# Layer 1 rewritten as one hand-ordered generator that overlaps round 0 and layer 2, with early constants moved to the right-hand pool and more small slots

A Trainium2 kernel in Tile, reviewed for correctness before it was run.

## The reference

~~~python
import numpy as np
import jax
import jax.numpy as jnp
def _softmax(x, axis=-1):
    return jax.nn.softmax(x, axis=axis)
def _gelu(x):
    return jax.nn.gelu(x, approximate=True)
def _silu(x):
    return jax.nn.silu(x)
def _sigmoid(x):
    return jax.nn.sigmoid(x)
def _layernorm(x, axis=-1, eps=1e-5):
    m = jnp.mean(x, axis=axis, keepdims=True)
    v = jnp.var(x, axis=axis, keepdims=True)
    return (x - m) / jnp.sqrt(v + eps)
def _scatter_add(tgt, idx, src, axis=0):
    return tgt.at[idx].add(src)
def _segment_sum(src, seg, n):
    return jax.ops.segment_sum(src, seg, n)
kernel_name = 'mk_adj_preln_d4_adj_128_4bd874'
def setup_inputs(seed: int = 0):
    np.random.seed(seed)
    _w = jnp.asarray
    def _rec_inputs():
        import jax
        import jax.numpy as jnp
        _gk = jax.random.key(seed)
        x = -0.000125 + 0.9999 * jax.random.normal(jax.random.fold_in(_gk, 1), (32, 512, 128), jnp.float32)
        _a = jax.random.bernoulli(jax.random.fold_in(_gk, 2), 0.0625, (512, 512))
        _a = jnp.logical_or(_a, jnp.swapaxes(_a, -1, -2))
        _a = jnp.logical_or(_a, jnp.eye(512, dtype=bool))
        _af = _a.astype(jnp.float32)
        _af = _af * jax.random.uniform(jax.random.fold_in(_gk, 3), (512, 512), jnp.float32, 0.05, 0.999837)
        adj = _af
        return x, adj
    x, adj = _rec_inputs()
    def _L0_gnn_setup():
        import jax, jax.numpy as jnp
        import numpy as np
        NEG = -9000000000000000.0
        key = jax.random.key(seed)
        k1, k2, k3, k4 = jax.random.split(key, 4)
        B, N, F_in, F_out, MAX_E = (16384, 16, 128, 128, 256)
        inp = jax.random.normal(k1, (B, N, F_in), dtype=jnp.float32)
        adj = jax.random.uniform(k2, (N, N), dtype=jnp.float32)
        limit = 1.414 * np.sqrt(6.0 / (F_in + F_out))
        W = jax.random.uniform(k3, (2, F_in, F_out), dtype=jnp.float32, minval=-limit, maxval=limit)
        e = jnp.ones((1, MAX_E), dtype=jnp.float32)
        stdv = 1.0 / np.sqrt(F_out)
        bias = jax.random.uniform(k4, (F_out,), dtype=jnp.float32, minval=-stdv, maxval=stdv)
        return {'input': inp, 'adj': adj, 'W': W, 'e': e, 'bias': bias}
    _L0_gnn_all = _L0_gnn_setup()
    _L0_gnn_in = {k: v for k, v in _L0_gnn_all.items() if k in ('W', 'e', 'bias', )}
    del _L0_gnn_all
    def _L1_gnn_setup():
        import jax, jax.numpy as jnp
        import numpy as np
        B, N, F_IN, F_OUT, ORDERS = (32, 2048, 128, 128, 2)
        NUM_MATRICES = 2 * ORDERS + 1
        def _cheb_hops(x0, A, orders):
            hops = []
            x1 = jnp.einsum('bnf,nw->bwf', x0, A)
            hops.append(x1)
            xk_1, xk_2 = (x1, x0)
            for _ in range(2, orders + 1):
                x2 = 2.0 * jnp.einsum('bnf,nw->bwf', xk_1, A) - xk_2
                hops.append(x2)
                xk_1, xk_2 = (x2, xk_1)
            return hops
        key = jax.random.key(seed)
        k1, k2, k3, k4, k5 = jax.random.split(key, 5)
        X = jax.random.normal(k1, (B, N, F_IN), dtype=jnp.float32)
        A1 = jax.random.uniform(k2, (N, N), dtype=jnp.float32) * (2.0 / N)
        A2 = jax.random.uniform(k3, (N, N), dtype=jnp.float32) * (2.0 / N)
        stdv = 1.0 / np.sqrt(F_OUT)
        Theta1 = jax.random.uniform(k4, (F_IN * NUM_MATRICES, F_OUT), dtype=jnp.float32, minval=-stdv, maxval=stdv)
        bias = jax.random.uniform(k5, (F_OUT,), dtype=jnp.float32, minval=-stdv, maxval=stdv)
        return {'X': X, 'A1': A1, 'A2': A2, 'Theta1': Theta1, 'bias': bias}
    _L1_gnn_all = _L1_gnn_setup()
    _L1_gnn_in = {k: v for k, v in _L1_gnn_all.items() if k in ('Theta1', 'bias', )}
    del _L1_gnn_all
    def _L2_gnn_setup():
        import jax, jax.numpy as jnp
        import numpy as np
        N, D, B = (8192, 128, 2)
        key = jax.random.key(seed)
        ks = jax.random.split(key, 9)
        H = jax.random.normal(ks[0], (B, N, D), dtype=jnp.float32)
        A = jax.random.uniform(ks[1], (N, N), dtype=jnp.float32)
        coeff = jax.random.uniform(ks[2], (N, N), dtype=jnp.float32) / N
        s_d = 1.0 / np.sqrt(D)
        s_2d = 1.0 / np.sqrt(2 * D)
        psi_w = jax.random.normal(ks[3], (D, D), dtype=jnp.float32) * s_d
        psi_b = jnp.zeros((D,), dtype=jnp.float32)
        phi1_w = jax.random.normal(ks[4], (2 * D, D), dtype=jnp.float32) * s_2d
        phi1_b = jnp.zeros((D,), dtype=jnp.float32)
        phi2_w = jax.random.normal(ks[5], (D, D), dtype=jnp.float32) * s_d
        phi2_b = jnp.zeros((D,), dtype=jnp.float32)
        return {'H': H, 'A': A, 'coeff': coeff, 'psi_w': psi_w, 'psi_b': psi_b, 'phi1_w': phi1_w, 'phi1_b': phi1_b, 'phi2_w': phi2_w, 'phi2_b': phi2_b}
    _L2_gnn_all = _L2_gnn_setup()
    _L2_gnn_in = {k: v for k, v in _L2_gnn_all.items() if k in ('psi_w', 'psi_b', 'phi1_w', 'phi1_b', 'phi2_w', 'phi2_b', )}
    del _L2_gnn_all
    def _L3_gnn_setup():
        import jax, jax.numpy as jnp
        import numpy as np
        B, N, D = (4, 8192, 128)
        key = jax.random.key(seed)
        kx, ka, kq, kk, kv = jax.random.split(key, 5)
        x = jax.random.normal(kx, (B, N, D), dtype=jnp.float32)
        mask = (jax.random.uniform(ka, (N, N)) < 0.05).astype(jnp.float32)
        A_shape = jnp.clip(mask + jnp.eye(N, dtype=jnp.float32), 0.0, 1.0)
        q = jax.random.normal(kq, (D, D), dtype=jnp.float32)
        k = jax.random.normal(kk, (D, D), dtype=jnp.float32)
        v = jax.random.normal(kv, (D, D), dtype=jnp.float32)
        return {'x': x, 'A_shape': A_shape, 'q': q, 'k': k, 'v': v}
    _L3_gnn_all = _L3_gnn_setup()
    _L3_gnn_in = {k: v for k, v in _L3_gnn_all.items() if k in ('q', 'k', 'v', )}
    del _L3_gnn_all
    return {
        "x": x,
        "adj": adj,
        "L0_gnn_W": _L0_gnn_in["W"],
        "L0_gnn_e": _L0_gnn_in["e"],
        "L0_gnn_bias": _L0_gnn_in["bias"],
        "L1_gnn_Theta1": _L1_gnn_in["Theta1"],
        "L1_gnn_bias": _L1_gnn_in["bias"],
        "L2_gnn_psi_w": _L2_gnn_in["psi_w"],
        "L2_gnn_psi_b": _L2_gnn_in["psi_b"],
        "L2_gnn_phi1_w": _L2_gnn_in["phi1_w"],
        "L2_gnn_phi1_b": _L2_gnn_in["phi1_b"],
        "L2_gnn_phi2_w": _L2_gnn_in["phi2_w"],
        "L2_gnn_phi2_b": _L2_gnn_in["phi2_b"],
        "L3_gnn_q": _L3_gnn_in["q"],
        "L3_gnn_k": _L3_gnn_in["k"],
        "L3_gnn_v": _L3_gnn_in["v"],
    }
def reference(x, adj, L0_gnn_W, L0_gnn_e, L0_gnn_bias, L1_gnn_Theta1, L1_gnn_bias, L2_gnn_psi_w, L2_gnn_psi_b, L2_gnn_phi1_w, L2_gnn_phi1_b, L2_gnn_phi2_w, L2_gnn_phi2_b, L3_gnn_q, L3_gnn_k, L3_gnn_v):
    import jax
    import jax.numpy as jnp
    def _L0_gnn_ref(input, adj, W, e, bias):
        import jax, jax.numpy as jnp
        import numpy as np
        NEG = -9000000000000000.0
        h0 = jnp.einsum('bnf,fg->bng', input, W[0])
        h1 = jnp.einsum('bnf,fg->bng', input, W[1])
        m = adj > 0
        idx = jnp.cumsum(m.reshape(-1).astype(jnp.int32)) - 1
        vals = e[0][idx].reshape(adj.shape)
        A = jnp.where(m, vals, jnp.float32(NEG))
        A = jax.nn.softmax(A, axis=1)
        M = jnp.eye(adj.shape[0], dtype=A.dtype)
        out = jnp.einsum('ij,bjg->big', A * M, h0) + jnp.einsum('ij,bjg->big', A * (1.0 - M), h1)
        return out + bias[None, None, :]
    def _L1_gnn_ref(X, A1, A2, Theta1, bias):
        import jax, jax.numpy as jnp
        import numpy as np
        B, N, F_IN, F_OUT, ORDERS = (32, 2048, 128, 128, 2)
        NUM_MATRICES = 2 * ORDERS + 1
        def _cheb_hops(x0, A, orders):
            hops = []
            x1 = jnp.einsum('bnf,nw->bwf', x0, A)
            hops.append(x1)
            xk_1, xk_2 = (x1, x0)
            for _ in range(2, orders + 1):
                x2 = 2.0 * jnp.einsum('bnf,nw->bwf', xk_1, A) - xk_2
                hops.append(x2)
                xk_1, xk_2 = (x2, xk_1)
            return hops
        xs = [X] + _cheb_hops(X, A1, ORDERS) + _cheb_hops(X, A2, ORDERS)
        x = jnp.stack(xs, axis=2)
        b, n = (X.shape[0], X.shape[1])
        x = x.reshape(b, n, -1)
        out = jax.nn.relu(x @ Theta1 + bias)
        return out
    def _L2_gnn_ref(H, A, coeff, psi_w, psi_b, phi1_w, phi1_b, phi2_w, phi2_b):
        import jax, jax.numpy as jnp
        import numpy as np
        N, D, B = (8192, 128, 2)
        weights = coeff * A
        features = jax.nn.relu(jnp.einsum('bnd,de->bne', H, psi_w) + psi_b)
        messages = jnp.einsum('nm,bnd->bmd', weights, features)
        phi_in = jnp.concatenate((messages, H), axis=-1)
        h = jax.nn.relu(jnp.einsum('bnk,kd->bnd', phi_in, phi1_w) + phi1_b)
        return jnp.einsum('bnd,de->bne', h, phi2_w) + phi2_b
    def _L3_gnn_ref(x, A_shape, q, k, v):
        import jax, jax.numpy as jnp
        import numpy as np
        B, N, D = (4, 8192, 128)
        input_dimension = x.shape[-1]
        Q = x @ q
        K = x @ k
        A = jnp.einsum('bnd,bmd->bnm', Q, K)
        A = A / jnp.sqrt(jnp.float32(input_dimension))
        A = jnp.tanh(A / 8.0) * 8.0
        A = jnp.exp(A) * A_shape
        A = A / jnp.sum(A, axis=-1, keepdims=True)
        out = A @ x @ v
        return out
    h = jnp.maximum(_layernorm(x, axis=-1), 0.0)
    x = x + _L0_gnn_ref(h, adj, L0_gnn_W, L0_gnn_e, L0_gnn_bias)
    h = jnp.maximum(_layernorm(x, axis=-1), 0.0)
    x = x + _L1_gnn_ref(h, adj, adj, L1_gnn_Theta1, L1_gnn_bias)
    h = jnp.maximum(_layernorm(x, axis=-1), 0.0)
    x = x + _L2_gnn_ref(h, adj, adj, L2_gnn_psi_w, L2_gnn_psi_b, L2_gnn_phi1_w, L2_gnn_phi1_b, L2_gnn_phi2_w, L2_gnn_phi2_b)
    h = jnp.maximum(_layernorm(x, axis=-1), 0.0)
    x = x + _L3_gnn_ref(h, adj, L3_gnn_q, L3_gnn_k, L3_gnn_v)
    return x
~~~

## The kernel before

This version passed the check below.

Parts that the change does not touch are left out, as marked.

~~~python
import math
from contextlib import ExitStack
import concourse.bass as bass
import concourse.tile as tile
from concourse import mybir
from concourse.masks import make_identity
from concourse._compat import with_exitstack
F32 = mybir.dt.float32
F32R = mybir.dt.float32r
F16 = mybir.dt.float16
BF16 = mybir.dt.bfloat16
AF = mybir.ActivationFunctionType
OP = mybir.AluOpType
AX = mybir.AxisListType
P = 128
QR = 32
NQR = P // QR
NEG = 9000000000000000.0
PARTS = ("high", "low", "mid")
EPS = 1e-5
LOW = 4096.0
DOWN = 1.0 - 1.0 / 8192.0
UP = 1.0 + 1.0 / 4096.0
@with_exitstack
def kernel_body(
    ctx: ExitStack,
    tc: tile.TileContext,
    x: bass.AP,
    adj: bass.AP,
    w_l0: bass.AP,
    e_l0: bass.AP,
    bias_l0: bass.AP,
    theta: bass.AP,
    bias_l1: bass.AP,
# ... lines 35 to 39 left out
    phi2_b: bass.AP,
    q_w: bass.AP,
    k_w: bass.AP,
    v_w: bass.AP,
    out: bass.AP,
):
    nc = tc.nc
    B, N, D = x.shape
    NT = N // P
    NE = e_l0.shape[1]
    NK = NE // P
    NQ = B // 2
    const = ctx.enter_context(tc.tile_pool(name="const", bufs=1))
    xpool = ctx.enter_context(tc.tile_pool(name="xpool", bufs=NQ // 4))
    stats = ctx.enter_context(tc.tile_pool(name="stats", bufs=NQ + 2))
    psum = ctx.enter_context(tc.tile_pool(name="psum", bufs=8, space=bass.MemoryType.PSUM))
    work = ctx.enter_context(tc.tile_pool(name="work", bufs=4))
    early_scope = ExitStack()
    region0 = early_scope.enter_context(tc.tile_pool(name="early", bufs=2, side="right"))
    bounce = ctx.enter_context(tc.tile_pool(name="bounce", bufs=4, space=bass.MemoryType.DRAM))
    def bank(name):
        return psum.tile([P, 512], F32, tag="bank", name=name)
    def tiles(ap):
        return ap.rearrange("p (t f) -> p t f", f=D)
    def blk(t):
        return slice(t * P, (t + 1) * P)
    def square_tile(name):
        return region0.tile([P, NT, N], F32, tag="square", name=name, bufs=2)
    def matrix_tile(name, dtype=F32):
        return const.tile([P, NT, N], dtype, tag="matrix", name=name, bufs=3)
    def wide_tile(name, dtype=F32):
        return after.tile([P, 4, N], dtype, tag="wide", name=name, bufs=6)
    def small_tile(name, dtype=F32):
        return after.tile([P, N], dtype, tag="small", name=name, bufs=11)
    def crossed(ap):
        return ap.rearrange("p (a b c) -> p b a c", a=NT, b=NQR)
    def split(ap):
        return ap.rearrange("p (a b c) -> p a b c", a=NT, b=NQR)
    def load_crossed(dst, src):
        for b in range(NQR):
            tc.keep_in_program_order(
                nc.sync.dma_start(dst[:, b, :], src.rearrange("(a b c) w -> b a c w", a=NT, c=QR)[b]))
    adj_s = matrix_tile("adj_s")
    adj_r = adj.rearrange("(t p) j -> p t j", p=P)
    for t in range(NT):
        (nc.scalar if t % 2 else nc.sync).dma_start(adj_s[:, t, :], adj_r[:, t, :])
    xq, xt = [], []
    def x_tile(pool, bufs):
        x = pool.tile([P, 2, 2, NT, D], F32, tag="x", name=f"x_{len(xq)}", bufs=bufs)
        xq.append(x)
        xt.extend([x[:, 0], x[:, 1]])
    for _ in range(NQ // 4):
        x_tile(xpool, NQ // 4)
    def load_x(b):
        return nc.sync.dma_start(xt[b // 2][:, b % 2], x[b].rearrange("(t p) f -> p t f", p=P))
    def load_rows(ap, name):
        o = ap.shape[0] // P
        w = const.tile([P, o, ap.shape[1]], F32, name=name)
        nc.sync.dma_start(w, ap.rearrange("(o f) g -> f o g", f=P))
        return w
    def load_bcast(ap, name):
        w = const.tile([P, D], F32, name=name)
        nc.sync.dma_start(w, bass.AP(tensor=ap.tensor, offset=ap.offset, ap=[[0, P], [1, D]]))
        return w
    def spread(w, n):
        return w[:, None, :].to_broadcast([P, n, D])
    for b in range(2):
        load_x(b)
    qw = load_rows(q_w, "qw")[:, 0, :]
    kw = load_rows(k_w, "kw")[:, 0, :]
    ecol = const.tile([P, NK], F32, name="ecol")
    nc.sync.dma_start(ecol, e_l0.rearrange("o (k p) -> p (o k)", p=P))
    elast = const.tile([P, 1], F32, name="elast")
    nc.sync.dma_start(elast, bass.AP(tensor=e_l0.tensor, offset=e_l0.offset + NE - 1, ap=[[0, P], [1, 1]]))
    for b in range(2, 4):
        load_x(b)
    w0 = const.tile([P, 2, D], F32, name="w0")
    nc.sync.dma_start(w0, w_l0.rearrange("o f g -> f o g"))
    b0 = load_bcast(bias_l0, "b0")
    for b in range(4, B // 2):
        load_x(b)
    th = load_rows(theta, "th")
    b1 = load_bcast(bias_l1, "b1")
    psi = load_rows(psi_w, "psi")[:, 0, :]
    psib = load_bcast(psi_b, "psib")
    phi1 = load_rows(phi1_w, "phi1")
    phi1b = const.tile([P, 1], F32, name="phi1b")
    nc.sync.dma_start(phi1b, phi1_b.rearrange("(p o) -> p o", o=1))
    phi2 = load_rows(phi2_w, "phi2")[:, 0, :]
    phi2b = load_bcast(phi2_b, "phi2b")
    vw = load_rows(v_w, "vw")[:, 0, :]
    last = ctx.enter_context(tc.tile_pool(name="last", bufs=1))
    prep_scope = ExitStack()
    prep = prep_scope.enter_context(tc.tile_pool(name="prep", bufs=1))
    by_source = tc.manual_schedule(engines={mybir.EngineType.PE, mybir.EngineType.DVE,
                                            mybir.EngineType.Activation, mybir.EngineType.Pool})
    by_source.__enter__()
    cols = prep.tile([P, N], F16, name="cols")
    nc.gpsimd.iota(cols, pattern=[[1, N]], base=0, channel_multiplier=0,
                   allow_small_or_imprecise_dtypes=True)
    rows = prep.tile([P, NT], F32, name="rows")
    nc.gpsimd.iota(rows, pattern=[[P, NT]], base=0, channel_multiplier=1,
                   allow_small_or_imprecise_dtypes=True)
    ident = const.tile([P, P], F32, name="ident")
    make_identity(nc, ident)
    eps = const.tile([P, 1], F32, name="eps")
    nc.vector.memset(eps, EPS)
    nc.scalar.activation(prep.tile([P, 1], F32, name="powers"), eps, AF.Exp)
    minus_half = const.tile([P, NT, 2], F32, name="minus_half")
    nc.vector.memset(minus_half, -0.5)
    ones = const.tile([P, P], F32, name="ones")
    nc.vector.memset(ones, 1.0)
    known = prep.tile([P, NT, 2], F16, name="known")
    nc.vector.tensor_copy(known[:, :, 1], rows)
    upto = prep.tile([P, NT, N], F16, name="upto")
    for t in range(NT):
        nc.vector.tensor_scalar(upto[:, t, :], cols, rows[:, t : t + 1], None, OP.is_ge)
    shift, scale = {}, {}
    def ln_stats(q):
        for _ in stats_steps(q):
            pass
    def early_stats(q, whole):
        st = stats.tile([P, NT, 2, 3], F32, tag="bn", name=f"bn_{q}", bufs=4)
        sd = stats.tile([P, NT, 2], F32, tag="sd", name=f"sd_{q}", bufs=4)
        rs = stats.tile([P, NT, 2], F32, tag="rs", name=f"rs_{q}")
        sh = stats.tile([P, NT, 2], F32, tag="sh", name=f"sh_{q}")
        shift[q] = sh.rearrange("p k e -> p (k e)")
        scale[q] = rs.rearrange("p k e -> p (k e)")
        for b in range(2):
            for k in range(2 * b, 2 * b + 2):
# ... lines 170 to 172 left out
            if whole and b == 0:
                yield
                continue
            half = slice(0 if whole else 2 * b, 2 * b + 2)
            nc.gpsimd.tensor_scalar(sd[:, half], st[:, half, :, 2], 1.0 / D, EPS, OP.mult, OP.add)
            nc.gpsimd.tensor_scalar(sh[:, half], st[:, half, :, 1], -1.0, None, OP.mult)
            nc.gpsimd.tensor_tensor(rs[:, half], sd[:, half], minus_half[:, half], OP.pow)
            nc.gpsimd.tensor_mul(sh[:, half], sh[:, half], rs[:, half])
            yield
    def stats_steps(q):
        st = stats.tile([P, NT, 2, 3], F32, tag="bn", name=f"bn_{q}", bufs=4)
# ... lines 184 to 188 left out
        sd = stats.tile([P, NT, 2], F32, tag="sd", name=f"sd_{q}", bufs=4)
        rs = stats.tile([P, NT, 2], F32, tag="rs", name=f"rs_{q}")
        sh = stats.tile([P, NT, 2], F32, tag="sh", name=f"sh_{q}")
        nc.scalar.activation(sd, st[:, :, :, 2], AF.Sqrt, bias=eps, scale=1.0 / D)
        yield
        nc.vector.reciprocal(rs, sd)
        nc.vector.scalar_tensor_tensor(sh, st[:, :, :, 1], -1.0, rs, OP.mult, OP.mult)
        shift[q] = sh.rearrange("p k e -> p (k e)")
        scale[q] = rs.rearrange("p k e -> p (k e)")
    def normed_tile(q):
        return work.tile([P, 2, NT, D], F32, tag="h", name=f"h_{q}", bufs=3)
    def normed_steps(q, h):
        for b in range(2):
            for t in range(NT):
                i = b * NT + t
                nc.scalar.activation(h[:, b, t, :], xt[q][:, b, t, :], AF.Relu,
                                     bias=shift[q][:, i : i + 1], scale=scale[q][:, i : i + 1])
                yield
    def normed(q):
        h = normed_tile(q)
        for _ in normed_steps(q, h):
            pass
        return h
    def feature_major(name):
        return work.tile([P, NQR, 2, P], F32, tag="hT", name=name, bufs=4)
    def pe_steps(h, name, hT, copy=nc.scalar.copy):
        ps = [bank(f"p_{name}_{b}") for b in range(2)]
        for b in range(2):
            for t in range(NT):
                nc.tensor.transpose(ps[b][:, blk(t)], h[:, b, t, :], ident)
        yield
        for b, p in enumerate(ps):
            (copy[b] if isinstance(copy, tuple) else copy)(
                hT[:, :, b, :].rearrange("p b (a c) -> p b a c", c=QR), crossed(p))
            yield
    def transposed(h, name):
        done = {}
        for _ in turn_steps(h, name, done):
            pass
        return done[name]
    def turn_steps(h, name, done):
        hb = late.tile([P, NQR, 2, NT, QR], F32, tag="hb", name=f"hb_{name}", bufs=2)
        for b in range(2):
            nc.vector.transpose(hb[:, :, b].rearrange("p j t r -> p t j r"),
                                h[:, b].rearrange("p t (j c) -> p t j c", c=QR))
            yield
        d = bounce.tile([NQR, QR, NQR, 2 * P], F32, tag="d", name=f"d_{name}")
        hT = feature_major(name)
        held = tc.keep_in_program_order if name.startswith("hT0") else lambda step: step
        for i in range(NQR):
            held(nc.sync.dma_start(d[:, :, i, :].rearrange("j c e -> c j e"),
                                   hb[i * QR : (i + 1) * QR].rearrange("c j b t r -> c j (b t r)")))
        held(nc.sync.dma_start(hT.rearrange("p i b n -> p (i b n)"), d.rearrange("j c i e -> (j c) (i e)")))
        done[name] = hT
    H = N // 2
# ... lines 244 to 247 left out
    def att_sums():
        a11, a12 = attT[:, 0:2, 0:H], attT[:, 2:4, 0:H]
        a21, a22 = attT[:, 0:2, H:N], attT[:, 2:4, H:N]
        extra = region0.tile([P, 3, 2, H], F32, tag="sums", name="sums_att", bufs=1)
        s1, s2, s4 = extra[:, 0], extra[:, 1], extra[:, 2]
        sums["att"] = {1: a11, 2: a12, 3: s4, 4: a22, 5: s1, 6: s2, 7: a21}
        yield
        for out, p, bank_of, half, first in ((s1, a21, 2, 1, False), (s2, s1, 0, 0, False),
                                             (a21, a21, 0, 0, True), (s4, s2, 2, 0, True)):
            for k in range(2):
                b = pt[bank_of + k][:, half * H : half * H + H]
                if out is s1:
                    nc.vector.tensor_add(out[:, k], b, p[:, k])
                elif first:
                    nc.vector.tensor_sub(out[:, k], b, p[:, k])
                else:
                    nc.vector.tensor_sub(out[:, k], p[:, k], b)
            yield
    def right_steps(half, name, engs, right):
        b11, b12, b21, b22 = half(0, 0), half(0, 1), half(1, 0), half(1, 1)
        t = [region0.tile([P, 2, 2, D], F32, tag="rt", name=f"rt_{name}_{i}", bufs=6) for i in range(4)]
# ... lines 269 to 272 left out
    ORDER = ((1, "a", True), (6, "c", True), (5, "d", True), (7, "c", False), (2, "a", False),
             (4, "c", False), (3, "d", False))
    ORDER0 = (ORDER[0], ORDER[4]) + ORDER[1:4] + ORDER[5:]
    def products(name, form, left, right, evict, order=ORDER, on=lambda k, p: p):
        banks = {}
        for k, g, first in order:
# ... lines 279 to 282 left out
            yield
    def by_token(p, a, b, first):
        for i in range(2):
            for k in range(2):
# ... lines 287 to 289 left out
    def u_tile(name):
        return region0.tile([P, 2, H], F32, tag="u", name=f"u_{name}", bufs=3)
    def mixed_parts(name, left, right, dst):
        p = bank(f"p_{name}")
        for part in range(3):
# ... lines 295 to 298 left out
    def three(name):
        return [small_tile(f"{part}_{name}", F32R) for part in PARTS]
    def moving_parts(x, high, low, mid):
        nc.scalar.activation(high, x, AF.Copy, scale=DOWN)
        nc.gpsimd.tensor_sub(low, x, high.bitcast(F32))
        nc.vector.scalar_tensor_tensor(mid, x, 1.0 / UP, high.bitcast(F32), OP.mult, OP.subtract)
    def scaled_parts(x_low, high, low, mid):
        nc.scalar.activation(high, x_low, AF.Copy, scale=DOWN / LOW)
        nc.vector.scalar_tensor_tensor(low, high.bitcast(F32), -LOW, x_low, OP.mult, OP.add)
        nc.gpsimd.tensor_sub(mid, high.bitcast(F32), low.bitcast(F32))
    def fixed_parts(x, high, low, mid):
        nc.scalar.activation(high, x, AF.Copy, scale=DOWN)
        nc.gpsimd.tensor_sub(x, x, high.bitcast(F32))
        nc.scalar.activation(low, x, AF.Copy, scale=LOW)
        nc.gpsimd.tensor_sub(mid, high.bitcast(F32), low.bitcast(F32))
    def at(hT, b):
        return lambda t: hT[:, t, b, :]
    def columns(xT):
        return lambda t: xT[:, blk(t)]
    def projected(name, *terms):
        p = bank(name)
        for t in range(NT):
# ... lines 321 to 324 left out
    def quad_tile(name):
        return region0.tile([P, 2, 2 * N], F32, tag="quad", name=name, bufs=2)
# ... lines 327 to 353 left out
    adjT_d = bounce.tile([N, N], F32, tag="adjT", name="adjT_d", bufs=1)
    def turn_adj():
        ab = last.tile([P, N // QR, NT, QR], F32, tag="x", name="adj_squares")
# ... lines 357 to 368 left out
    m = prep.tile([P, NT, N], F16, name="m")
    rc = prep.tile([P, NT], F32, name="rc")
    att = square_tile("att")
    ident16 = prep.tile([P, P], F16, name="ident16")
# ... lines 373 to 378 left out
    rch = prep.tile([P, NT], F16, name="rch")
# ... lines 380 to 388 left out
    qkT = prep.tile([P, 2, D], F32, name="qkT")
# ... lines 390 to 396 left out
    qk = const.tile([P, D], F32, name="qk")
# ... lines 398 to 401 left out
    incl = prep.tile([P, NT], F32, name="incl")
    nc.vector.tensor_copy(incl, pi[:, :NT])
    before = prep.tile([P, NT], F32, name="before")
# ... lines 405 to 407 left out
    elastn = prep.tile([P, 1], F32, name="elastn")
    nc.gpsimd.tensor_scalar(elastn, elast, -1.0, None, OP.mult)
    ecoln = prep.tile([P, NK], F32, name="ecoln")
    nc.gpsimd.tensor_scalar(ecoln, ecol, -1.0, None, OP.mult)
    parts = []
    for i in range(3):
        eh = prep.tile([P, NK], BF16, name=f"eh_{i}")
        nc.gpsimd.tensor_copy(eh, ecoln)
        part = prep.tile([P, NK], F32, name=f"part_{i}")
# ... lines 417 to 424 left out
    of_row = prep.tile([P, NT, NE], F16, name="of_row")
    pg = [bank(f"p_row_{i}").rearrange("p (j k) -> p j k", j=2) for i in range(NT // 2)]
    for t in range(NT):
        s = prep.tile([P, NE], F16, tag="lt", name=f"lt_{t}", bufs=2)
# ... lines 429 to 440 left out
    pgs = prep.tile([P, NT, NE], F16, name="pgs")
    nc.scalar.copy(pgs[:, 0:2, :], pg[0])
    nc.vector.tensor_copy(pgs[:, 2:4, :], pg[1])
    row_of = prep.tile([P, NK], F32, name="row_of")
    nc.vector.tensor_copy(row_of, pb[:, :, 1])
    rest = prep.tile([P, NK], F32, name="rest")
# ... lines 447 to 462 left out
    col_of = prep.tile([P, NK], F32, name="col_of")
    at_row = prep.tile([P, NK, N], BF16, name="at_row")
    at_col = prep.tile([P, NK, N], BF16, name="at_col")
    at_part = prep.tile([P, 3, NK, N], BF16, name="at_part")
    us = [prep.tile([P, N], F32, tag="u", name=f"u_{t}", bufs=NT) for t in range(NT)]
    next(early[1])
    for kk in range(NK):
        s = prep.tile([P, N], F16, tag="scr", name=f"scr_c{kk}", bufs=2)
# ... lines 471 to 481 left out
    diag = prep.tile([P, NT, P], F32, name="diag")
    least = prep.tile([P, NT], F32, name="least")
    total = prep.tile([P, NT], F32, name="total")
# ... lines 485 to 550 left out
    late = ctx.enter_context(tc.tile_pool(name="late", bufs=4))
    own_scope = ExitStack()
    owns = own_scope.enter_context(tc.tile_pool(name="owns", bufs=6, side="right"))
    for _ in range(NQ // 4, NQ // 2 - 1):
        x_tile(late, NQ // 4 - 1)
    def straight(hT, b, scale, name):
        s = owns.tile([P, N], F32, tag="hs", name=name, bufs=6)
# ... lines 558 to 588 left out
    def normalise(q):
        h[q] = normed_tile(q)
        go(normed_steps(q, h[q]))
    def turn(q):
        if q not in turning:
            turning[q] = turn_steps(h[q], f"hT0_{q}", hT)
# ... lines 595 to 602 left out
    def x_block(r, I, b):
        return xq[r][:, :, b, 2 * I : 2 * I + 2, :]
    def of_pairs(ap):
        return ap.rearrange("p i (w f) -> p w i f", w=2)
    def halves(p):
        return p.rearrange("p (i e) -> p i e", i=2)
    def straight_block(p, src, I, weight, first):
        for i in range(2):
            for w in range(2):
                nc.tensor.matmul(p[:, (2 * i + w) * D : (2 * i + w + 1) * D], src(w)[:, blk(2 * I + i)], weight,
                                 start=(first and i == 0 and w == 0), stop=True, skip_group_check=True)
    def round0(r):
        now = rights.pop(r)
        if r == 0:
            adiag.append(region0.tile([P, N], F32, tag="rt", name="adiag", bufs=6))
            p_adiag = bank("p_adiag")
        A, C = 2 * r, 2 * r + 1
        def x_of(I, b):
            return x_block(r, I, b)
        def diagonal(p, I, b, first):
            straight_block(p, lambda w: hd[A + w, b], I, w0[:, 0, :], first)
        u = [u_tile(f"l0_{r}_{i}") for i in range(3)]
# ... lines 625 to 646 left out
        def upper(p):
            diagonal(p, 0, 0, False)
            nc.vector.tensor_add(x_of(0, 0), of_pairs(halves(p)), x_of(0, 0))
        def add(I, b, i):
            nc.gpsimd.tensor_add(x_of(I, b), x_of(I, b), of_pairs(u[i]))
        more = r + 1 < NQ // 2
        nothing = iter(())
        stats_a, stats_c = ahead.get(A + 5, nothing), ahead.get(C + 5, nothing)
        own_a, own_c = own.pop(A - 2, nothing), own.pop(C - 2, nothing)
        for i, _ in enumerate(products(f"l0_{r}", by_token, sums["att"], now, evict,
                                          ORDER if r else ORDER0)):
            if r == 0:
                if i == 0:
                    transpose_rows(pt, att, 2)
                    transpose_rows(pt, att, 3)
                    att_copies((0, 1, nc.scalar.copy), (1, 1, nc.vector.tensor_copy))
                    next(left_of_att)
                    next(left_of_att)
                    go(early_stats_2)
                    att_copies((2, 1, nc.scalar.copy), (3, 1, nc.scalar.copy))
                elif i == 1:
                    for t in range(NT):
                        nc.tensor.matmul(p_adiag[:, blk(t)], ones, diag[:, t, :], start=True, stop=True)
                    nc.scalar.copy(adiag[0], p_adiag)
                    go(normal[2], NT + 1)
                    diagonal_of(0, 0)
                    go(ln3, NT + 1)
                    go(normal[2])
                    next(left_of_att)
                    next(left_of_att)
                    next(squares)
                    go(ln3)
                elif i == 2:
                    diagonal_of(0, 1)
                    add(1, 0, 0)
                elif i == 3:
                    next(turned[2])
                    go(turned[2])
                    add(0, 1, 1)
                    bias(0)
                    normalise(3)
                    go(ahead[4], NT)
                    go(squares)
                elif i == 4:
                    upper(held["a"])
                    turned.append(pe_steps(h[3], "hT0_3", hT[3]))
                    next(turned[3])
                    go(ahead[4])
                    add(1, 1, 2)
                    go(turned[3])
                    go(projection(2))
                    normalise(4)
                    go(ahead[5], NT)
                    bias(1)
                    go(turn(4))
                    go(ahead[5])
                elif i == 5:
                    go(projection(3))
                    go(right_of(1))
                    diagonal_of(1, 0)
                    normalise(5)
                elif i == 6:
                    go(stats_c, NT)
                continue
            if i == 0:
                if C + 2 < NQ:
                    go(turn(C + 2))
                if A + 4 < NQ:
                    normalise(A + 4)
                diagonal_of(r, 1)
                add(1, 0, 0)
            elif i == 1:
                add(0, 1, 1)
                go(stats_a, NT + 1)
                go(own_a, NT)
                if more:
                    bias(r + 1)
                go(stats_a)
                go(own_a)
            elif i == 2:
                if more:
                    go(projection(A + 2))
            elif i == 3:
                add(1, 1, 2)
                if not more:
                    next(next_layer)
                if C + 4 < NQ:
                    normalise(C + 4)
                if r >= 3:
                    go(sums_ahead, 2)
            elif i == 4:
                if A + 4 < NQ:
                    go(turn(A + 4))
            elif i == 5:
                if more:
                    go(projection(C + 2))
                    go(right_of(r + 1))
                    diagonal_of(r + 1, 0)
                go(stats_c, NT + 1)
                go(own_c, NT)
            elif i == 6:
                go(stats_c)
        p = bank(f"p_l0_{r}_e")
        diagonal(p, 1, 1, True)
        nc.vector.tensor_add(x_of(1, 1), of_pairs(halves(p)), x_of(1, 1))
        if r == 0:
            go(stats_c)
        go(own_c)
        own[A], own[C] = stats_steps(A), stats_steps(C)
        if r + NQ // 4 < NQ // 2:
            loads(r + NQ // 4)
    def layer0_stats():
        yield
        go(own[NQ - 2])
        go(own[NQ - 1])
    x1 = []
    def layer1(r):
        A, C = 2 * r, 2 * r + 1
        h, hT, parts, x1 = {}, {}, {}, {}
        def turned(q):
            crossed_hT = transposed(h[q], f"hT1_{q}")
            hT[q] = work.tile([P, 2, N], F32, tag="hT", name=f"hs_{q}", bufs=4)
            for b in range(2):
                nc.gpsimd.tensor_copy(split(hT[q][:, b]), crossed_hT[:, :, b, :].rearrange("p b (a c) -> p a b c", c=QR))
        def split_up(q):
            for b in range(2):
                parts[q, b] = three(f"h_{q}_{b}")
                moving_parts(h[q][:, b].rearrange("p t f -> p (t f)"), *parts[q, b])
        def first(q):
            for b in range(2):
                x1[q, b] = small_tile(f"x1T_{q}_{b}")
                mixed_parts(f"x1T_{q}_{b}", adj_parts, parts[q, b], x1[q, b])
        def rows(q, b):
            return columns(hT[q][:, b])
        def weighed(q):
            for b in range(2):
                j = 2 * (q % 2) + b
                p = projected(f"p_w_{q}_{b}", (rows(q, b), th[:, 1, :]), (columns(x1[q, b]), th[:, 2, :]))
                high, low, mid = (tiles_of(part)[:, :, j, :] for part in w1)
                nc.scalar.activation(high, p, AF.Copy, scale=DOWN)
                nc.vector.tensor_sub(low, p, high.bitcast(F32))
                nc.vector.scalar_tensor_tensor(mid, p, 1.0 / UP, high.bitcast(F32), OP.mult, OP.subtract)
        def tiles_of(part):
            return part.rearrange("p t (w f) -> p t w f", f=D)
        h[A] = normed(A)
        yield
        turned(A)
        if r:
            split_up(A)
        h[C] = normed(C)
        yield
        if not r:
            split_up(A)
        first(A)
        turned(C)
        split_up(C)
        yield
        w1 = [wide_tile(f"w_{part}_{r}", F32R) for part in PARTS]
        weighed(A)
        first(C)
        yield
        sooner = r == 0 or C == NQ - 1
        if sooner:
            weighed(C)
        yield
        if not sooner:
            weighed(C)
        for i in range(NT):
            p = bank(f"p_l1_{r}_{i}")
            for j in range(4):
                nc.tensor.matmul(p[:, blk(j)], rows(2 * r + j // 2, j % 2)(i), th[:, 0, :],
                                 start=(j == 0), stop=False, skip_group_check=True)
            for part in range(3):
                for t in range(NT):
                    nc.tensor.matmul(p, adj_parts[part][:, t, blk(i)], w1[part][:, t, :],
                                     start=False, stop=(part == 2 and t == NT - 1), skip_group_check=True)
            y = small_tile(f"y_{r}_{i}")
            nc.vector.scalar_tensor_tensor(tiles(y), tiles(p), UP, spread(b1, 4), OP.mult, OP.add)
            x = xq[r].rearrange("p w b t f -> p (w b) t f")[:, :, i, :]
            nc.vector.scalar_tensor_tensor(x, tiles(y), 0.0, x, OP.max, OP.add)
        if C < NQ - 1:
            ln_stats(A)
            ln_stats(C)
    def layer1_stats():
        ln_stats(NQ - 2)
        yield
        ln_stats(NQ - 1)
    msgs, values, qk_parts = [], {}, []
    def values_tile(q, b):
        r = q + 2 * b
        if r not in values:
            values[r] = wide_tile(f"hv_{r}")
        return values[r].rearrange("p t n -> p (t n)").rearrange("p (b n) -> p b n", b=2)[:, b]
    def layer2(q):
        h = normed(q)
        yield
        hT = transposed(h, f"hT2_{q}")
        yield
        yield
        feat = []
        for b in range(2):
            pf = projected(f"p_feat_{q}_{b}", (at(hT, b), psi))
            feat.append(small_tile(f"feat_{q}_{b}"))
            nc.vector.tensor_add(tiles(feat[b]), pf, spread(psib, NT))
            nc.scalar.activation(feat[b], feat[b], AF.Relu)
        right = [three(f"feat_{q}_{b}") for b in range(2)]
        for b in range(2):
            moving_parts(feat[b], *right[b])
        yield
        if q % 2 == 0:
            msgs.append(wide_tile(f"msgT_{q}"))
        msgT = msgs[-1][:, 2 * (q % 2) : 2 * (q % 2) + 2]
        for b in range(2):
            mixed_parts(f"msgT_{q}_{b}", sq, right[b], msgT[:, b])
        for b in range(2):
            for i in range(0, NT, 2):
                xi = xt[q][:, b, i : i + 2, :]
                tc.keep_in_program_order(nc.gpsimd.tensor_add(xi, xi, spread(phi2b, 2)))
        yield
        h1T = msgT
        for b in range(2):
            ph = bank(f"p_phi1_{q}_{b}")
            nc.tensor.matmul(ph, phi1[:, 1, :], hT[:, :, b, :], start=True, stop=False)
            nc.tensor.matmul(ph, phi1[:, 0, :], msgT[:, b], start=False, stop=True)
            nc.scalar.activation(crossed(h1T[:, b]), split(ph), AF.Relu, bias=phi1b)
        yield
        for b in range(2):
            po = projected(f"p_l2_{q}_{b}", (columns(h1T[:, b]), phi2))
            nc.vector.tensor_add(xt[q][:, b], po, xt[q][:, b])
        ln_stats(q)
    def layer3(q):
        h = normed(q)
        yield
        hT = transposed(h, f"hT3_{q}")
        yield
        keys = {}
        def key_parts(b):
            both = wide_tile(f"key_{q}_{b}", F32R)
            keys[b] = [both[:, i].rearrange("p (t n) -> p t n", t=NQR) for i in range(3)]
            moving_parts(hT[:, :, b, :], *keys[b])
        if not qk_parts:
            parts = small_tile("qk_parts", F32R).rearrange("p (i f) -> p i f", f=D)
            qk_parts.extend(parts[:, i, :] for i in range(3))
            fixed_parts(qk, *qk_parts)
        key_parts(0)
        yield
        for b in range(2):
            pp = bank(f"p_qkh_{q}_{b}")
            for i in range(3):
                nc.tensor.matmul(pp, qk_parts[i], keys[b][i], start=(i == 0), stop=(i == 2))
            qkh = small_tile(f"qkh_{q}_{b}")
            nc.vector.tensor_scalar(crossed(qkh), split(pp), UP * LOW, None, OP.mult)
            query = three(f"query_{q}_{b}")
            scaled_parts(qkh, *query)
            pv = projected(f"p_hv_{q}_{b}", (at(hT, b), vw))
            hv = values_tile(q, b)[:, : NT * (D + 1)].rearrange("p (t f) -> p t f", f=D + 1)
            nc.vector.memset(hv[:, :, D : D + 1], 1.0)
            nc.vector.tensor_copy(hv[:, :, :D], pv)
            yield
            ex = wide_tile(f"ex_{q}_{b}")
            for t in range(NT):
                ps = bank(f"p_score_{q}_{b}_{t}")
                for i in range(3):
                    nc.tensor.matmul(ps, keys[b][i][:, t, :], query[i], start=(i == 0), stop=(i == 2))
                nc.scalar.activation(ex[:, t, :], ps, AF.Tanh, scale=UP / (8.0 * math.sqrt(D)))
            if b == 0:
                key_parts(1)
            for t in range(NT):
                nc.scalar.activation(ex[:, t, :], ex[:, t, :], AF.Exp, scale=8.0)
                eng = nc.gpsimd if t % 2 and q + b > 0 else nc.vector
                eng.tensor_mul(split(ex[:, t, :]), split(ex[:, t, :]), crossed(adjTx[0][:, t, :]))
            yield
            out_r = out[2 * q + b].rearrange("(t p) f -> p t f", p=P)
            rsum = stats.tile([P, NT], F32, tag="rsum", name=f"rsum_{q}_{b}", bufs=4)
            final = b == 1 and q == NQ - 1
            n = 1 if final else 2
            for i0 in range(0, NT, n):
                po = bank(f"p_av_{q}_{b}_{i0}").rearrange("p (i f) -> p i f", i=2)[:, :n]
                for i in range(n):
                    for t in range(NT):
                        nc.tensor.matmul(po[:, i, : D + 1], ex[:, t, blk(i0 + i)], hv[:, t, :],
                                         start=(t == 0), stop=(t == NT - 1))
                nc.vector.reciprocal(rsum[:, i0 : i0 + n], po[:, :, D])
                for i in range(n):
                    xi = xt[q][:, b, i0 + i, :]
                    nc.vector.scalar_tensor_tensor(xi, po[:, i, :D], rsum[:, i0 + i : i0 + i + 1], xi,
                                                   OP.mult, OP.add)
                if final:
                    nc.sync.dma_start(out_r[:, i0, :], xt[q][:, b, i0, :])
            if not final:
                nc.sync.dma_start(out_r, xt[q][:, b])
    adjTx, sq = [], []
    def square():
        raw = wide_tile("adj_crossed")
        load_crossed(raw, adj)
        yield
        sq.extend(wide_tile(f"sq_{part}", F32R) for part in PARTS[:2])
        for i in range(NT):
            row, (high, low) = raw[:, i, :], (part[:, i, :] for part in sq)
            nc.gpsimd.tensor_mul(row, row, row)
            nc.gpsimd.tensor_scalar(split(high), crossed(row), DOWN, 1.0, OP.mult, OP.mult)
            yield
            nc.gpsimd.tensor_sub(crossed(row), crossed(row), split(high.bitcast(F32)))
            nc.gpsimd.tensor_scalar(split(low), crossed(row), LOW, 1.0, OP.mult, OP.mult)
            yield
        sq.append(wide_tile(f"sq_{PARTS[2]}", F32R))
        for i in range(NT):
            high, low = (part[:, i, :].bitcast(F32) for part in sq[:2])
            nc.gpsimd.tensor_sub(sq[2][:, i, :], high, low)
    def load_mask():
        yield
        adjTx.append(matrix_tile("adjTx"))
        load_crossed(adjTx[0], adjT_d)
    next_layer = layer1(0)
    for r in range(NQ // 2):
        if r == NQ // 2 - 1:
            next(next_layer)
        round0(r)
    by_source.__exit__(None, None, None)
    own_scope.close()
    early_scope.close()
    after = ctx.enter_context(tc.tile_pool(name="after", bufs=6, side="right", reuse_waits="tile"))
    waiting = [[next_layer, layer1(1), layer0_stats()]]
    for r in range(2, NQ // 2):
        waiting += [[], [layer1(r)]]
    waiting[4].append(square())
    waiting[-1].append(layer2(0))
    waiting += [[layer2(q)] for q in range(1, NQ)]
    waiting[-NQ + 7].append(layer1_stats())
    waiting[-2].append(load_mask())
    waiting += [[layer3(q)] for q in range(NQ)]
    active = []
    while waiting or active:
        if waiting:
            active += waiting.pop(0)
        if not waiting and len(active) == 2:
            active.reverse()
        active = [g for g in active if next(g, active) is not active]
_INS = [
    "x", "adj", "L0_gnn_W", "L0_gnn_e", "L0_gnn_bias", "L1_gnn_Theta1", "L1_gnn_bias",
    "L2_gnn_psi_w", "L2_gnn_psi_b", "L2_gnn_phi1_w", "L2_gnn_phi1_b", "L2_gnn_phi2_w",
    "L2_gnn_phi2_b", "L3_gnn_q", "L3_gnn_k", "L3_gnn_v",
]
_OUTS = [((32, 512, 128), "float32")]
def kernel(**inputs):
# ... lines 992 to 998 left out
    for name in _INS:
        a = _np.ascontiguousarray(inputs[name])
        arrays[f"in_{name}_dram"] = a
        args.append(nc.dram_tensor(f"in_{name}_dram", a.shape, _mybir.dt.from_np(a.dtype), kind="ExternalInput").ap())
    for i, (shape, dtype) in enumerate(_OUTS):
        dt = _mybir.dt.from_np(_np.dtype(dtype))
        args.append(nc.dram_tensor(f"out_{i}_dram", shape, dt, kind="ExternalOutput").ap())
    with _tile.TileContext(nc) as tc:
# ... lines 1007 to 1011 left out
~~~

## The change

The change replaces the per-pair layer 1 generators by a single generator whose PE, DVE, ACT and Pool work is issued in source order, so that the mixing of one pair interleaves with the splitting, turning and first hop of the next. The adjacency square and the first steps of layer 2 are threaded into the same stream to fill gaps. Constants needed only early, up to the end of round 0, move into the right-hand pool that closes before `after` opens, which pays for most of two more `small` slots. The layer 1 epilogue now works in place in PSUM and needs no `y` tile.

~~~diff
--- before.py
+++ after.py
@@ -53,10 +53,10 @@
     xpool = ctx.enter_context(tc.tile_pool(name="xpool", bufs=NQ // 4))
     stats = ctx.enter_context(tc.tile_pool(name="stats", bufs=NQ + 2))
     psum = ctx.enter_context(tc.tile_pool(name="psum", bufs=8, space=bass.MemoryType.PSUM))
     work = ctx.enter_context(tc.tile_pool(name="work", bufs=4))
-    early_scope = ExitStack()
-    region0 = early_scope.enter_context(tc.tile_pool(name="early", bufs=2, side="right"))
+    region_scope = ExitStack()
+    region0 = region_scope.enter_context(tc.tile_pool(name="early", bufs=2, side="right"))
     bounce = ctx.enter_context(tc.tile_pool(name="bounce", bufs=4, space=bass.MemoryType.DRAM))
     def bank(name):
         return psum.tile([P, 512], F32, tag="bank", name=name)
     def tiles(ap):
@@ -69,9 +69,9 @@
         return const.tile([P, NT, N], dtype, tag="matrix", name=name, bufs=3)
     def wide_tile(name, dtype=F32):
         return after.tile([P, 4, N], dtype, tag="wide", name=name, bufs=6)
     def small_tile(name, dtype=F32):
-        return after.tile([P, N], dtype, tag="small", name=name, bufs=11)
+        return after.tile([P, N], dtype, tag="small", name=name, bufs=13)
     def crossed(ap):
         return ap.rearrange("p (a b c) -> p b a c", a=NT, b=NQR)
     def split(ap):
         return ap.rearrange("p (a b c) -> p a b c", a=NT, b=NQR)
@@ -91,32 +91,32 @@
     for _ in range(NQ // 4):
         x_tile(xpool, NQ // 4)
     def load_x(b):
         return nc.sync.dma_start(xt[b // 2][:, b % 2], x[b].rearrange("(t p) f -> p t f", p=P))
-    def load_rows(ap, name):
+    def load_rows(ap, name, pool=const):
         o = ap.shape[0] // P
-        w = const.tile([P, o, ap.shape[1]], F32, name=name)
+        w = pool.tile([P, o, ap.shape[1]], F32, name=name, bufs=1)
         nc.sync.dma_start(w, ap.rearrange("(o f) g -> f o g", f=P))
         return w
-    def load_bcast(ap, name):
-        w = const.tile([P, D], F32, name=name)
+    def load_bcast(ap, name, pool=const):
+        w = pool.tile([P, D], F32, name=name, bufs=1)
         nc.sync.dma_start(w, bass.AP(tensor=ap.tensor, offset=ap.offset, ap=[[0, P], [1, D]]))
         return w
     def spread(w, n):
         return w[:, None, :].to_broadcast([P, n, D])
     for b in range(2):
         load_x(b)
-    qw = load_rows(q_w, "qw")[:, 0, :]
-    kw = load_rows(k_w, "kw")[:, 0, :]
+    qw = load_rows(q_w, "qw", region0)[:, 0, :]
+    kw = load_rows(k_w, "kw", region0)[:, 0, :]
     ecol = const.tile([P, NK], F32, name="ecol")
     nc.sync.dma_start(ecol, e_l0.rearrange("o (k p) -> p (o k)", p=P))
     elast = const.tile([P, 1], F32, name="elast")
     nc.sync.dma_start(elast, bass.AP(tensor=e_l0.tensor, offset=e_l0.offset + NE - 1, ap=[[0, P], [1, 1]]))
     for b in range(2, 4):
         load_x(b)
-    w0 = const.tile([P, 2, D], F32, name="w0")
+    w0 = region0.tile([P, 2, D], F32, name="w0", bufs=1)
     nc.sync.dma_start(w0, w_l0.rearrange("o f g -> f o g"))
-    b0 = load_bcast(bias_l0, "b0")
+    b0 = load_bcast(bias_l0, "b0", region0)
     for b in range(4, B // 2):
         load_x(b)
     th = load_rows(theta, "th")
     b1 = load_bcast(bias_l1, "b1")
@@ -139,16 +139,16 @@
                    allow_small_or_imprecise_dtypes=True)
     rows = prep.tile([P, NT], F32, name="rows")
     nc.gpsimd.iota(rows, pattern=[[P, NT]], base=0, channel_multiplier=1,
                    allow_small_or_imprecise_dtypes=True)
-    ident = const.tile([P, P], F32, name="ident")
+    ident = region0.tile([P, P], F32, name="ident", bufs=1)
     make_identity(nc, ident)
     eps = const.tile([P, 1], F32, name="eps")
     nc.vector.memset(eps, EPS)
     nc.scalar.activation(prep.tile([P, 1], F32, name="powers"), eps, AF.Exp)
     minus_half = const.tile([P, NT, 2], F32, name="minus_half")
     nc.vector.memset(minus_half, -0.5)
-    ones = const.tile([P, P], F32, name="ones")
+    ones = region0.tile([P, P], F32, name="ones", bufs=1)
     nc.vector.memset(ones, 1.0)
     known = prep.tile([P, NT, 2], F16, name="known")
     nc.vector.tensor_copy(known[:, :, 1], rows)
     upto = prep.tile([P, NT, N], F16, name="upto")
@@ -754,84 +754,117 @@
         go(own_c)
         own[A], own[C] = stats_steps(A), stats_steps(C)
         if r + NQ // 4 < NQ // 2:
             loads(r + NQ // 4)
-    def layer0_stats():
-        yield
-        go(own[NQ - 2])
-        go(own[NQ - 1])
-    x1 = []
-    def layer1(r):
-        A, C = 2 * r, 2 * r + 1
-        h, hT, parts, x1 = {}, {}, {}, {}
-        def turned(q):
-            crossed_hT = transposed(h[q], f"hT1_{q}")
-            hT[q] = work.tile([P, 2, N], F32, tag="hT", name=f"hs_{q}", bufs=4)
+    def layer1(more, square):
+        h, hT, hs, parts, x1, w = {}, {}, {}, {}, {}, {}
+        normal, turning = {}, {}
+        def normalised(q, n=2 * NT):
+            if q >= NQ:
+                return
+            if q not in normal:
+                h[q] = normed_tile(q)
+                normal[q] = normed_steps(q, h[q])
+            go(normal[q], n)
+        def turn(q, n=3):
+            if q >= NQ:
+                return
+            if q not in turning:
+                turning[q] = turn_steps(h[q], f"hT1_{q}", hT)
+            go(turning[q], n)
+        def straighten(q):
+            hs[q] = work.tile([P, 2, N], F32, tag="hT", name=f"hs_{q}", bufs=4)
             for b in range(2):
-                nc.gpsimd.tensor_copy(split(hT[q][:, b]), crossed_hT[:, :, b, :].rearrange("p b (a c) -> p a b c", c=QR))
-        def split_up(q):
-            for b in range(2):
+                nc.gpsimd.tensor_copy(split(hs[q][:, b]), hT[f"hT1_{q}"][:, :, b, :].rearrange("p b (a c) -> p a b c", c=QR))
+        def split_up(q, b):
+            if q < NQ:
                 parts[q, b] = three(f"h_{q}_{b}")
                 moving_parts(h[q][:, b].rearrange("p t f -> p (t f)"), *parts[q, b])
-        def first(q):
-            for b in range(2):
+        def first(q, b):
+            if q < NQ:
                 x1[q, b] = small_tile(f"x1T_{q}_{b}")
                 mixed_parts(f"x1T_{q}_{b}", adj_parts, parts[q, b], x1[q, b])
-        def rows(q, b):
-            return columns(hT[q][:, b])
-        def weighed(q):
-            for b in range(2):
-                j = 2 * (q % 2) + b
-                p = projected(f"p_w_{q}_{b}", (rows(q, b), th[:, 1, :]), (columns(x1[q, b]), th[:, 2, :]))
-                high, low, mid = (tiles_of(part)[:, :, j, :] for part in w1)
-                nc.scalar.activation(high, p, AF.Copy, scale=DOWN)
-                nc.vector.tensor_sub(low, p, high.bitcast(F32))
-                nc.vector.scalar_tensor_tensor(mid, p, 1.0 / UP, high.bitcast(F32), OP.mult, OP.subtract)
-        def tiles_of(part):
-            return part.rearrange("p t (w f) -> p t w f", f=D)
-        h[A] = normed(A)
-        yield
-        turned(A)
-        if r:
-            split_up(A)
-        h[C] = normed(C)
-        yield
-        if not r:
-            split_up(A)
-        first(A)
-        turned(C)
-        split_up(C)
-        yield
-        w1 = [wide_tile(f"w_{part}_{r}", F32R) for part in PARTS]
-        weighed(A)
-        first(C)
-        yield
-        sooner = r == 0 or C == NQ - 1
-        if sooner:
-            weighed(C)
-        yield
-        if not sooner:
-            weighed(C)
-        for i in range(NT):
+        def weighed(q, b):
+            r, j = q // 2, 2 * (q % 2) + b
+            if j == 0:
+                w[r] = [wide_tile(f"w_{part}_{r}", F32R) for part in PARTS]
+            p = projected(f"p_w_{q}_{b}", (columns(hs[q][:, b]), th[:, 1, :]), (columns(x1[q, b]), th[:, 2, :]))
+            high, low, mid = (part.rearrange("p t (w f) -> p t w f", f=D)[:, :, j, :] for part in w[r])
+            nc.scalar.activation(high, p, AF.Copy, scale=DOWN)
+            nc.vector.tensor_sub(low, p, high.bitcast(F32))
+            nc.vector.scalar_tensor_tensor(mid, p, 1.0 / UP, high.bitcast(F32), OP.mult, OP.subtract)
+        def mix(r, i):
             p = bank(f"p_l1_{r}_{i}")
             for j in range(4):
-                nc.tensor.matmul(p[:, blk(j)], rows(2 * r + j // 2, j % 2)(i), th[:, 0, :],
+                nc.tensor.matmul(p[:, blk(j)], columns(hs[2 * r + j // 2][:, j % 2])(i), th[:, 0, :],
                                  start=(j == 0), stop=False, skip_group_check=True)
             for part in range(3):
                 for t in range(NT):
-                    nc.tensor.matmul(p, adj_parts[part][:, t, blk(i)], w1[part][:, t, :],
+                    nc.tensor.matmul(p, adj_parts[part][:, t, blk(i)], w[r][part][:, t, :],
                                      start=False, stop=(part == 2 and t == NT - 1), skip_group_check=True)
-            y = small_tile(f"y_{r}_{i}")
-            nc.vector.scalar_tensor_tensor(tiles(y), tiles(p), UP, spread(b1, 4), OP.mult, OP.add)
+            nc.vector.scalar_tensor_tensor(tiles(p), tiles(p), UP, spread(b1, 4), OP.mult, OP.add)
             x = xq[r].rearrange("p w b t f -> p (w b) t f")[:, :, i, :]
-            nc.vector.scalar_tensor_tensor(x, tiles(y), 0.0, x, OP.max, OP.add)
-        if C < NQ - 1:
-            ln_stats(A)
-            ln_stats(C)
-    def layer1_stats():
-        ln_stats(NQ - 2)
-        yield
-        ln_stats(NQ - 1)
+            nc.vector.scalar_tensor_tensor(x, tiles(p), 0.0, x, OP.max, OP.add)
+        normalised(0)
+        yield
+        turn(0)
+        normalised(1)
+        yield
+        split_up(0, 0)
+        first(0, 0)
+        split_up(0, 1)
+        straighten(0)
+        turn(1)
+        for r in range(NQ // 2):
+            A, C = 2 * r, 2 * r + 1
+            last = r == NQ // 2 - 1
+            if r == 0:
+                first(A, 1)
+                split_up(C, 0)
+                split_up(C, 1)
+                straighten(C)
+            else:
+                split_up(A, 1)
+                straighten(A)
+                mix(r - 1, 0)
+                normalised(C, NT)
+                turn(C, 1)
+                mix(r - 1, 1)
+                normalised(C)
+                turn(C)
+                mix(r - 1, 2)
+                split_up(C, 0)
+                go(square, r > 3)
+                mix(r - 1, 3)
+                split_up(C, 1)
+                first(A, 1)
+            weighed(A, 0)
+            weighed(A, 1)
+            go(square, r > 2)
+            first(C, 0)
+            normalised(A + 2, NT)
+            if last:
+                more(0)
+            for q in (A - 2, C - 2) if r else (NQ - 2, NQ - 1):
+                ln_stats(q) if r else go(own[q])
+            first(C, 1)
+            if r:
+                straighten(C)
+            split_up(A + 2, 0)
+            normalised(A + 2)
+            go(square, r > 3)
+            weighed(C, 0)
+            weighed(C, 1)
+            go(square, r > 3)
+            turn(A + 2)
+            first(A + 2, 0)
+            if r == 0:
+                normalised(C + 2, 0)
+        more(1)
+        for i in range(NT):
+            mix(r, i)
+            more(2 + i)
+        yield
     msgs, values, qk_parts = [], {}, []
     def values_tile(q, b):
         r = q + 2 * b
         if r not in values:
@@ -956,24 +989,32 @@
     def load_mask():
         yield
         adjTx.append(matrix_tile("adjTx"))
         load_crossed(adjTx[0], adjT_d)
-    next_layer = layer1(0)
+    second = [layer2(q) for q in range(NQ)]
+    made_square = square()
+    def more(step):
+        if step in (0, 1):
+            next(second[0])
+        elif step == 2:
+            next(second[0])
+            next(second[1])
+        elif step == 3:
+            next(second[1])
+            ln_stats(NQ - 2)
+            ln_stats(NQ - 1)
+    next_layer = layer1(more, made_square)
     for r in range(NQ // 2):
         if r == NQ // 2 - 1:
             next(next_layer)
         round0(r)
+    own_scope.close()
+    region_scope.close()
+    after = ctx.enter_context(tc.tile_pool(name="after", bufs=6, side="right", reuse_waits="tile"))
+    next(next_layer)
+    go(made_square)
     by_source.__exit__(None, None, None)
-    own_scope.close()
-    early_scope.close()
-    after = ctx.enter_context(tc.tile_pool(name="after", bufs=6, side="right", reuse_waits="tile"))
-    waiting = [[next_layer, layer1(1), layer0_stats()]]
-    for r in range(2, NQ // 2):
-        waiting += [[], [layer1(r)]]
-    waiting[4].append(square())
-    waiting[-1].append(layer2(0))
-    waiting += [[layer2(q)] for q in range(1, NQ)]
-    waiting[-NQ + 7].append(layer1_stats())
+    waiting = [second[:2]] + [[second[q]] for q in range(2, NQ)]
     waiting[-2].append(load_mask())
     waiting += [[layer3(q)] for q in range(NQ)]
     active = []
     while waiting or active:
~~~

## The check

The check is the build for the chip, then a run in the instruction-level simulator with its race detector on. The run must end, and the outputs must be finite and agree with the reference within bounds. The ways it can end:

A. it passes
B. a data race: two accesses to the same memory (SBUF, PSUM or DRAM) that nothing orders, a PSUM bank conflict among them
C. a semaphore race: a wait that different increments can meet, or an increment or clear that is not ordered with a wait and can change what the wait sees
D. deadlock or hang: instructions wait on each other for ever, whether the build finds the cycle, the simulator stops, or the run times out
E. NaN or inf turns up in an output or on the way
F. wrong values: finite, but they differ from the reference by more than the check allows
G. a read of memory that was never written or still holds another tile's data, or an access out of bounds
H. the build refuses the kernel: no space, an operand or instruction that the hardware rules do not allow, or a check of the builder such as low-precision accumulation
I. the chip stops the program with an error

## The review, before the run

**Order of statistics against x updates (least trust).** `mix(r, i)` adds layer 1's result to one token block only: `x = xq[r].rearrange("p w b t f -> p (w b) t f")[:, :, i, :]`. All four calls must precede any `ln_stats` of that pair.

- Pairs 0 to 6 are safe. `mix(r - 1, 0..3)` all stand before `ln_stats(A - 2)` and `ln_stats(C - 2)` in the next trip.
- The last pair is handled by `for i in range(NT): mix(r, i); more(2 + i)`. The calls are `more(2)` after block 0, `more(3)` after block 1, then `more(4)` and `more(5)`, which match no branch.
- `elif step == 3` runs `ln_stats(NQ - 2)` and `ln_stats(NQ - 1)`. They are therefore traced after `mix(7, 1)` and before `mix(7, 2)` and `mix(7, 3)`.

`ln_stats` drains `stats_steps`, whose `st` of `[P, NT, 2, 3]` covers all eight (b, t) rows of x. Blocks t = 2 and 3 of q = 14 and 15 are thus measured on x as layer 0 left it. DVE is under `manual_schedule`, and dependency tracking follows program order. The later write becomes a write-after-read edge, so the stale read is perfectly ordered and no detector objects.

The size is not small. An adj column has about 63 nonzeros of mean about 0.5, so its sum is about 33. With h of mean about 0.4, one hop gives about 13 and the second term about 2·33·13 ≈ 870. Through Theta1, layer 1 adds hundreds to x.

The stale spread is of order 1. Layer 2's `normed(14)` and `normed(15)` therefore scale blocks 2 and 3 by a factor hundreds too large. `msgT` spreads this to every node of batches 28 to 31. Everything stays finite: tanh bounds the scores, and layer 3 normalises again.

**`small`, 13 slots.** Live count in source order peaks in the r ≥ 1 branch at `first(A, 1)`. The earlier x1 (1), parts of (A,1), (C,0) and (C,1) (9) and the new x1 (1) make 11. Safe.

**`wide`, 6 slots.** `w[r]` takes 3, and it dies at `mix(r, 3)` before `w[r+1]` is written. `raw` plus two `sq` parts make 6. Square steps: 1 at r = 3, 4 at r = 4, 4 at r = 5. The tenth, at r = 6, makes `sq[2]` after `raw` is finished. Safe.

**`hT`, 4 slots.** The peak is hs A−2, hs C−2, hs A and hT1_C, which is 4. At the end, hs14, hs15, hT2_0 and hT2_1 also make 4. Safe.

**`h` (3) and `hb` (2).** Each `h` is turned and split before the slot is needed. `normalised(A + 2, NT)` fills exactly b = 0 before `split_up(A + 2, 0)` reads it. Safe.

**`rs`/`sh`, 18 slots.** Layer 2 entries replace layer 1 entries whose `normalised` calls already stand earlier. Safe.

**Space.** Two extra `small` slots cost 4096 B per partition, and the six constants moved out of `const` return 3584 B. The visible tiles sum to about 211.9 kB against about 208 KiB, the usable size the Trainium skill's "SBUF — State Buffer" page gives. Tight, with some tiles hidden, but it appears to fit. During round 0 the total is unchanged.

**Lifetime of moved tiles.** `qw`, `kw`, `w0`, `b0`, `ident` and `ones` have no visible use after `region_scope.close()`. Layer 1 uses `turn_steps` and layers 2 and 3 use `transposed`, not `pe_steps`.

**PSUM in `mix`.** One PSUM tensor input per DVE instruction, fp32 output in place. Only j = 0 has `start`; the later columns meet cleared bits and overwrite, as the skill's "PSUM — Partial Sum Buffer" page describes. Unchanged and safe.

**Generators.** `own[14]` and `own[15]` are drained at r = 0, before `normalised(14)`. `second[0]` and `second[1]` enter the final loop one step apart, as before.

Chances: A 4%, B 2%, C 1%, D 5%, E 1%, F 81%, G 1%, H 5%, I 0%.
Forecast: F.

## The result

The version gave wrong values.

~~~text
output 0 (32, 512, 128): relative error 1.614e+00 (under 2e-2 is asked for); farthest at (28, 125, 6): 12433.423828125 for 46.71263885498047
~~~

## The repair

A later version passed the same check. Against the failing version:

~~~diff
--- before.py
+++ after.py
@@ -994,18 +994,19 @@
     made_square = square()
     def more(step):
         if step in (0, 1):
             next(second[0])
         elif step == 2:
             next(second[0])
             next(second[1])
         elif step == 3:
             next(second[1])
+        elif step == 5:
             ln_stats(NQ - 2)
             ln_stats(NQ - 1)
     next_layer = layer1(more, made_square)
     for r in range(NQ // 2):
         if r == NQ // 2 - 1:
             next(next_layer)
         round0(r)
     own_scope.close()
     region_scope.close()
~~~

## Why

**The fault.** Layer 1 finishes its last pair with these lines, after the trip loop has ended with `r` at 7 (`NQ // 2` is 8):

`for i in range(NT): mix(r, i); more(2 + i)` (two body lines in the code)

`NT` is 512 / 128 = 4, so the emitted order is `mix(7, 0)`, `more(2)`, `mix(7, 1)`, `more(3)`, `mix(7, 2)`, `more(4)`, `mix(7, 3)`, `more(5)`. In the failing version `elif step == 3:` holds `ln_stats(NQ - 2)` and `ln_stats(NQ - 1)`. Steps 4 and 5 match no branch.

Each `mix(r, i)` updates one token block of the pair, through `x = xq[r].rearrange("p w b t f -> p (w b) t f")[:, :, i, :]`. `stats_steps` fills `rs` and `sh` for all eight (b, t) rows of a q at once. The statistics of q = 14 and 15 are therefore taken when blocks 0 and 1 hold layer 1's result. Blocks 2 and 3 still hold the x that layer 0 left.

Nothing recomputes them before layer 2 uses them. `layer2(14)` and `layer2(15)` call `normed`, which uses these `shift` and `scale` columns on x that has since been updated in all four blocks. Layer 1 adds far more to x than its spread after layer 0, by estimate hundreds against order 1. The normalised h of blocks 2 and 3 therefore comes out much too large.

**How the message arises.** The output is written by `out[2 * q + b]` with rows `"(t p) f"`. The farthest element (28, 125, 6) is thus q = 14, b = 0, block t = 0, partition 125. Block 0 had correct statistics, since `mix(7, 0)` precedes `more(3)`.

Its error must have come from other nodes. `mixed_parts(f"msgT_{q}_{b}", sq, right[b], msgT[:, b])` sums features over all tokens of the batch, so the inflated features of blocks 2 and 3 reach every node. The result is finite, 12433.4 where 46.7 is expected.

**Why no detector spoke.** The stale blocks had been written, and the statistics read precedes the later write in the order of the code. Tile keeps that order as a write-after-read dependency. There is no race, no unwritten memory and no NaN, only a comparison that fails.

**The repair.** The added line `elif step == 5:` moves the two `ln_stats` calls to `more(5)`, which follows `mix(7, 3)`. All four blocks are then final. `next(second[1])` stays at step 3, and this is safe because it advances layer 2 for q = 1, whose statistics were taken in the trip r = 1.

This cures the fault rather than silencing the check: the statistics now read the data that `normed` will scale. It also restores the earlier kernel's order, where `ln_stats` came after the whole `for i in range(NT)` loop or later, in `layer1_stats`. The repair changes no other line, so the `small` count of 13, the moved constants and the in-place PSUM epilogue were not at fault.

**Not settled.** No intermediate values were printed. The size of the inflation is an estimate, and the share of the relative error 1.614 that each of the batches 28 to 31 contributes is not shown.

## On a chip

The fault would also give wrong output on a chip, because the statistics are ordered before the last two x updates by the program itself and no timing enters. This rests on the code; no chip run is shown.

## The review in hindsight

The review found the fault and chose the right letter. The deciding step was to expand `more(2 + i)` against the branches of `more` and place `elif step == 3` between `mix(7, 1)` and `mix(7, 2)`. It set this against the fact that `mix` writes one block while the statistics cover four. It checked the other seven pairs too and found them sound, which narrowed the fault to q = 14 and 15.

Its prediction that `msgT` would spread the error "to every node of batches 28 to 31" fits the reported place, which lies in batch 28 but in block 0, one of the blocks with correct statistics. Its magnitudes were rough estimates, and the run neither confirms nor refutes them beyond the finite, much too large value.

## What to carry to other kernels

When a loop's tail is split into numbered steps so that other work can be threaded in, write out the full sequence of calls for the last trip. Check each whole-tile reduction against the last partial write of its input. Automatic dependency tracking protects the order in the source, so a reduction placed too early, over memory already written, reads old but valid data. Here it was the comparison with the reference that showed it. The worst element need not lie in the block that was read stale, because later mixing across tokens carries the error elsewhere.
